# A change to a kernel

A Trainium2 kernel in raw Bass for eight cores. Each change is traced through the code before it is run; then its result is given, and at the end why.

## The inputs

The reference program's inputs, by name, type and shape, before any split over the cores:

~~~text
x: float32 [8, 256, 128]
ctx_1024: float32 [8, 256, 128]
g_xattn: float32 [2]
g_ffn: float32 [2]
L0_xattn_WK: float32 [128, 128]
L0_xattn_WV: float32 [128, 128]
L0_xattn_WQ: float32 [128, 128]
L0_ffn_w_gate: float32 [512, 128]
L0_ffn_w_up: float32 [512, 128]
L0_ffn_w_down: float32 [128, 512]
L1_xattn_Wq: float32 [128, 128]
L1_xattn_Wkv: float32 [128, 256]
L1_ffn_norm_w: float32 [128]
L1_ffn_wq: float32 [128, 2048]
L1_ffn_keys: float32 [8, 32, 2, 128]
L1_ffn_expert_down: float32 [1024, 128]
L1_ffn_expert_up: float32 [1024, 128]
~~~

## The kernel

This version passes the check below. Parts that the changes do not touch are left out, as marked.

~~~python
from contextlib import ExitStack
import numpy as np
import concourse.bass as bass
from concourse import mybir
F32 = mybir.dt.float32
BF16 = mybir.dt.bfloat16
ALU = mybir.AluOpType
ACT = mybir.ActivationFunctionType
AX = mybir.AxisListType
CORES = 8
P = 128
ROUND = 1.5 * 2.0 ** 23
NEG = -1.0e30
LN_EPS = 1e-5
RMS_EPS = 1e-5
SLACK = 2.0 ** -22
# ... lines 17 to 24 stand in the diff
                  Wq, Wkv, norm_w, wq, keys, expert_down, expert_up, out):
    SEQ, D = x.shape
    T = SEQ // P
    INNER = w_gate.shape[0]
    IC = INNER // P
    HEADS, NK = keys.shape[0], keys.shape[1]
    NE = NK * NK
    EC = NE // P
    HP = HEADS * 2
    PK = 2 * NK
    SIMW = HEADS * PK
    SCALE = 1.0 / float(np.sqrt(D))
    UNITS = T * HEADS
# ... lines 38 to 45 stand in the diff
    NC = NF + NK
    pe_units = [u for u in range(UNITS) if u not in POOL_UNITS]
    chosen = lambda u: SELECTS.index(u) + 1
# ... lines 49 to 51 left out
    with ExitStack() as stack:
        def sb(name, shape, dt=F32):
            return stack.enter_context(nc.sbuf_tensor(name, shape, dt))
        def sem(name):
            return stack.enter_context(nc.semaphore(name))
        ring = [stack.enter_context(nc.psum_tensor(f"ring{i}", [P, NE], F32)) for i in range(2)]
        summed = stack.enter_context(nc.psum_tensor("summed", [P, EC, P], F32))
        work = stack.enter_context(nc.psum_tensor("work", [P, NE], F32))
        bank = [work[:, i * 512:(i + 1) * 512] for i in range(2)]
# ... lines 61 to 68 stand in the diff
        minus_identb = sb("minus_identb", [P, P], BF16)
        ones = sb("ones", [P, P])
        centre = sb("centre", [P, P])
        causal = sb("causal", [P, P], BF16)
        pick_hm = sb("pick_hm", [P, NE], BF16)
        pick_lo = sb("pick_lo", [P, 2, NE], BF16)
# ... lines 75 to 89 left out
        norm_col = sb("norm_col", [P, 1])
# ... lines 91 to 97 left out
        downT = sb("downT", [P, NE])
        up = sb("up", [P, EC, P])
# ... lines 100 to 108 left out
        xs = sb("xs", [P, T, P])
        stats = sb("stats", [P, T, 6])
        mv = sb("mv", [P, T, 2])
        var_eps = sb("var_eps", [P, T])
        rstd = sb("rstd", [P, T])
        xhat = sb("xhat", [P, T, P])
        ctxT = sb("ctxT", [P, SEQ])
        xhatT = sb("xhatT", [P, SEQ])
        xsT = sb("xsT", [P, 2, SEQ])
        kqT = sb("kqT", [P, SEQ])
# ... lines 119 to 124 left out
        gate_rstd = sb("gate_rstd", [P, T])
        probs = sb("probs", [P, T, SEQ])
        probsT = sb("probsT", [P, T, T, P])
# ... lines 128 to 136 stand in the diff
        step = sb("step", [P, T])
        adeq_inv = sb("adeq_inv", [P, T])
        step_down = sb("step_down", [P, T])
        adeq = sb("adeq", [P, 3, T])
        hqT = sb("hqT", [P, SEQ], BF16)
        silu = sb("silu", [P, T, INNER])
        hh = sb("hh", [P, T, INNER])
        hhT = sb("hhT", [P, T, IC, P], BF16)
        xnT = sb("xnT", [P, SEQ])
        hidden = sb("hidden", [P, EC, SEQ])
# ... lines 147 to 153 stand in the diff
        second9 = sb("second9", [P, T, HEADS, 9])
        tail2 = sb("tail2", [P, T, HEADS, NK])
        top_half = sb("top_half", [P, T, HEADS])
        near2 = sb("near2", [P, T, HEADS, 2])
# ... lines 158 to 163 stand in the diff
            "x_in", "ctx_in", "wq0_in", "wk0_in", "v0_in", "kv1_in", "wq1_in", "gates_landed", "gate_in", "up_w_in",
            "down_w_in"))
        keys_landed, experts_in, norm_in, up_in, y_out = map(sem, (
            "keys_landed", "experts_in", "norm_in", "up_in", "y_out"))
        wq_landed = [sem("wq_low_landed"), sem("wq_high_landed")]
        pick_parts, norm_ready = map(sem, ("pick_parts", "norm_ready"))
        pool_const, dve_const, pick_const, gates_mm, gates_ready, w_turned, w_inT_ready, w_qk_mm = map(sem, (
            "pool_const", "dve_const", "pick_const", "gates_mm", "gates_ready", "w_turned", "w_inT_ready", "w_qk_mm"))
        w_qk_ready, abs_summed, abs_mm, w_mean_ready, w_inv_ready, w_rounded, tern_ready, tern_turned = map(sem, (
            "w_qk_ready", "abs_summed", "abs_mm", "w_mean_ready", "w_inv_ready", "w_rounded", "tern_ready",
            "tern_turned"))
        ternT_ready, c_down_ready, keys_turned, keysT_ready, wq_turned, wqT_ready, down_turned = map(sem, (
            "ternT_ready", "c_down_ready", "keys_turned", "keysT_ready", "wq_turned", "wqT_ready", "down_turned"))
        downT_ready, keys_folded, w_folded_ready, w_sim_mm, w_sim_ready = map(sem, (
            "downT_ready", "keys_folded", "w_folded_ready", "w_sim_mm", "w_sim_ready"))
        ln_stats, ln_aggr, ln_eps_added, rstd_ready, xhat_ready, ctx_turned, ctxT_ready, v_mm, v_ready = map(sem, (
            "ln_stats", "ln_aggr", "ln_eps_added", "rstd_ready", "xhat_ready", "ctx_turned", "ctxT_ready", "v_mm",
            "v_ready"))
        xhat_turned, xhatT_ready, kq_mm, kqT_ready, scores_mm, max_found, probs_ready, probs_turned = map(sem, (
            "xhat_turned", "xhatT_ready", "kq_mm", "kqT_ready", "scores_mm", "max_found", "probs_ready",
            "probs_turned"))
        probsT_ready, pv_mm, rinv_ready, rgate_ready, res_ready, centred, amax_ready, floor_sq_ready = map(sem, (
            "probsT_ready", "pv_mm", "rinv_ready", "rgate_ready", "res_ready", "centred", "amax_ready",
            "floor_sq_ready"))
        floor_ready, unit_ready, unit_inv_ready, step_ready, adeq_ready, adeq_inv_ready, floor_up_ready = map(sem, (
            "floor_ready", "unit_ready", "unit_inv_ready", "step_ready", "adeq_ready", "adeq_inv_ready",
# ... lines 190 to 200 stand in the diff
        hidden_mm, hidden_ready, top8_found, tail_ready, cand_ready, tail_added, first_done, first_removed = map(sem, (
            "hidden_mm", "hidden_ready", "top8_found", "tail_ready", "cand_ready", "tail_added", "first_done",
            "first_removed"))
        second_done, top_half_ready, slack_ready, near_ready, theta_ready, pairs_mm, pairs_read, pool_pairs, selected = map(sem, (
            "second_done", "top_half_ready", "slack_ready", "near_ready", "theta_ready", "pairs_mm", "pairs_read", "pool_pairs",
            "selected"))
        head_summed, gw_ready = map(sem, (
            "head_summed", "gw_ready"))
        out_mm, y_ready = map(sem, (
            "out_mm", "y_ready"))
# ... lines 211 to 213 left out
        def flat(t):
            return t.rearrange("p a b -> p (a b)")
        @block.sync
        def _(sp):
# ... lines 218 to 223 left out
            for i, gt in enumerate((g_xattn, g_ffn)):
                sp.dma_start(gates_in[0:1, 2 * i:2 * i + 2], gt.unsqueeze(0)).then_inc(gates_landed, 16)
            sp.dma_start(norm_row[:], norm_w.unsqueeze(0)).then_inc(norm_in, 16)
# ... lines 227 to 230 left out
            for j in range(2):
                sp.dma_start(wq_in[:, j * NE:(j + 1) * NE], wq[:, j * NE:(j + 1) * NE]).then_inc(wq_landed[j], 16)
            sp.dma_start(down_in[:], expert_down.rearrange("(c p) d -> p c d", p=P)).then_inc(experts_in, 16)
            sp.dma_start(up[:], expert_up.rearrange("(c p) d -> p c d", p=P)).then_inc(up_in, 16)
            for t in range(T):
                sp.wait_ge(y_ready, t + 1)
# ... lines 237 to 239 left out
        def _(pool):
            tt = nc.gpsimd.tensor_tensor
            nc.gpsimd.memset(ident[:], 0.0).then_inc(pool_const, 1)
            nc.gpsimd.memset(mhalf[:], -0.5).then_inc(pool_const, 1)
            nc.gpsimd.memset(identb[:], 0.0).then_inc(pool_const, 1)
# ... lines 245 to 252 stand in the diff
            nc.gpsimd.affine_select(out=causal[:], in_=causal[:], compare_op=ALU.is_ge, fill=NEG, base=0,
                                    pattern=[[-1, P]], channel_multiplier=1).then_inc(pool_const, 1)
            def rstd_of(nth):
                pool.wait_ge(ln_eps_added, nth + 1 if nth < 2 else T + 3)
                tt(rstd[:], var_eps[:], mhalf[:], ALU.pow).then_inc(rstd_ready, 1)
            def rstd_of_tile(t):
                pool.wait_ge(ln_eps_added, t + 3)
                tt(rstd[:, t:t + 1], var_eps[:, t:t + 1], mhalf[:, t:t + 1], ALU.pow).then_inc(rstd_ready, 1)
            def pick_rows():
                pool.wait_ge(pick_parts, 5)
                pool.wait_ge(xhat_ready, 1)
# ... lines 264 to 274 stand in the diff
            def candidates(t):
                s1 = sim[:, t, :].rearrange("p (h q k) -> p h q k", q=2, k=NK)[:, :, 0, :]
                tv = top8[:, t].rearrange("p (h q) r -> p h q r", q=2)
                pool.wait_ge(sim_ready, SIM_PARTS[t][-1])
                pool.wait_ge(top8_found, 2 * t + 2)
                last = tt(cand[:, t, :, 0:NK], s1, tv[:, :, 1, 0:1].broadcast_to([P, HEADS, NK]), ALU.add)
                at = NK
                for a, b, c in GRID:
                    shape = [P, HEADS, b - a, c - 1]
                    n = (b - a) * (c - 1)
                    last = tt(cand[:, t, :, at:at + n].rearrange("p h (a c) -> p h a c", c=c - 1),
                              tv[:, :, 1, 1:c].unsqueeze(2).broadcast_to(shape),
                              tv[:, :, 0, a:b].unsqueeze(3).broadcast_to(shape), ALU.add)
                    at += n
                last.then_inc(cand_ready, 1)
            def tail_candidates(t):
                tv = top8[:, t].rearrange("p (h q) r -> p h q r", q=2)
                pool.wait_ge(tail_ready, 2 * t + 2)
                tt(cand[:, t, :, NF:NC], tail2[:, t], tv[:, :, 0, 0:1].broadcast_to([P, HEADS, NK]),
                   ALU.add).then_inc(tail_added, 1)
            def pairs(u):
                t, h = divmod(u, HEADS)
                half = sim[:, t, h * PK:(h + 1) * PK].rearrange("p (q k) -> p q k", q=2)
                tt(weight[:, u, :].rearrange("p (i j) -> p i j", j=NK),
                   half[:, 0, :].unsqueeze(2).broadcast_to([P, NK, NK]),
                   half[:, 1, :].unsqueeze(1).broadcast_to([P, NK, NK]), ALU.add).then_inc(pool_pairs, 1)
            rstd_of(0)
            pick_rows()
            pool.wait_ge(floor_sq_ready, 1)
            tt(floor[:, 0, :], floor_sq[:], half[:], ALU.pow).then_inc(floor_ready, 1)
# ... lines 305 to 325 stand in the diff
            def keep_warm(times, to):
                for _ in range(times):
                    mm(to, warm_in[:], warm_in[:], start=True, stop=True, skip_group_check=True)
            spare_sum = summed[:, 7, :]
            spare_value = ring[1][:, 512:512 + P]
            spare_fold = bank[0][:, 384:512]
            def fold(layer):
                pe.wait_ge(w_inT_ready, layer + 1)
                mm(ring[1][:, layer * P:(layer + 1) * P], w_inT[:, 2 * layer, :], w_inT[:, 2 * layer + 1, :],
# ... lines 335 to 340 left out
            def turn_xhat():
                pe.wait_ge(xhat_ready, 1)
# ... lines 343 to 345 left out
            def turn_xs(layer, t):
                pe.wait_ge(res_ready, (layer + 1) * T + t + 1)
                turn(ring[0][:, t * 512:t * 512 + P], xs[:, t, :], ident[:]).then_inc(xs_turned, 1)
            def project(layer):
                pe.wait_ge(w_qk_ready, 1)
                pe.wait_ge(xhatT_ready, 1)
                mm(ring[0][:, 512:512 + SEQ], w_qk[:, 0, :], xhatT[:], start=True, stop=True).then_inc(kq_mm, 1)
            def project_tile(t):
                pe.wait_ge(w_qk_ready, 2)
                pe.wait_ge(xsT_ready, t + 1)
                mm(ring[0][:, t * 512 + P:t * 512 + 2 * P], w_qk[:, 1, :], xsT[:, 0, t * P:(t + 1) * P],
                   start=True, stop=True).then_inc(kq_mm, 1)
            def scores(q):
# ... lines 359 to 361 left out
                mm(scored[0][q][:, q * P:n], identb[:], causal[:], start=False, stop=True).then_inc(scores_mm, 1)
# ... lines 363 to 396 left out
            def gate_and_up(t):
                for i, done in ((0, gate_mm), (1, up_mm)):
                    if t == 0:
                        pe.wait_ge(ternT_ready, i + 1)
                    mm(ring[t][:, i * INNER:(i + 1) * INNER], hqT[:, t * P:(t + 1) * P], ffn_ternT[:, i, :],
                       start=True, stop=True).then_inc(done, 1)
            def turn_hidden(t):
                pe.wait_ge(hh_rounded, t + 1)
# ... lines 405 to 407 left out
                last.then_inc(hh_turned, 1)
            def contract(t):
                pe.wait_ge(silu_ready, T)
                pe.wait_ge(hhT_ready, t + 1)
                for c in range(IC):
                    last = mm(ring[1][:, t * 512:t * 512 + P], hhT[:, t, c, :],
                              ffn_ternT[:, 2, c * P:(c + 1) * P], start=(c == 0), stop=(c == IC - 1))
                last.then_inc(down_mm, 1)
            def turn_down(j):
                pe.wait_ge(experts_in, 16)
                for i in range(4):
                    last = turn(summed[:, 4 * j + i, :], down_in[:, 4 * j + i, :], ident[:])
# ... lines 420 to 426 stand in the diff
            pe.wait_ge(wq0_in, 16)
            turn(bank[0][:, P:2 * P], w_in[:, 1, :], ident[:]).then_inc(w_turned, 1)
            pe.wait_ge(ctx_in, 16)
            for t in range(T):
                last = turn(bank[1][:, t * P:(t + 1) * P], cin[:, t, :], ident[:])
            last.then_inc(ctx_turned, 1)
            keep_warm(6, spare_sum)
            fold(0)
            keep_warm(8, spare_sum)
# ... lines 436 to 447 left out
            mm(ring[0][:, 4:5], norm_row[0:1, :], ones[0:1, 0:1], start=True, stop=True).then_inc(gates_mm, 1)
            pe.wait_ge(abs_summed, 2)
            mm(ring[1][:, 0:2], ones[:], w_abs[:, 0:2], start=True, stop=True).then_inc(abs_mm, 1)
# ... lines 451 to 455 left out
            turn(ring[0][:, 512 + P:512 + 2 * P], w_kv1[:, 0:P], ident[:]).then_inc(w_turned, 1)
# ... lines 457 to 515 left out
            mm(ring[1][:, 512:512 + SIMW], centre[:], w_folded[:], start=True, stop=True).then_inc(w_sim_mm, 1)
# ... lines 517 to 521 left out
            keep_warm(10, spare_fold)
            turn_xs(1, 0)
            turn_probs(1, 1)
# ... lines 525 to 665 stand in the diff
        @block.scalar
        def _(act):
            cp = lambda o, i: nc.scalar.activation(o, i, ACT.Copy)
            def load_table(function):
                nc.scalar.activation(table_probe[:], minus_round[:], function)
# ... lines 671 to 673 left out
            load_table(ACT.Exp)
            def fold(layer):
                act.wait_ge(w_qk_mm, layer + 1)
                nc.scalar.activation(w_qk[:, layer, :], ring[1][:, layer * P:(layer + 1) * P], ACT.Copy,
                                     scale=SCALE).then_inc(w_qk_ready, 1)
            def turned_xhat():
                act.wait_ge(xhat_turned, 1)
                cp(xhatT[:], ring[0][:, 0:SEQ]).then_inc(xhatT_ready, 1)
            def turned_xs(layer, t):
                act.wait_ge(xs_turned, layer * T + t + 1)
                cp(xsT[:, layer, t * P:(t + 1) * P], ring[0][:, t * 512:t * 512 + P]).then_inc(xsT_ready, 1)
            def project(layer):
                act.wait_ge(kq_mm, 1)
                cp(kqT[:], ring[0][:, 512:512 + SEQ]).then_inc(kqT_ready, 1)
            def project_tile(t):
                act.wait_ge(kq_mm, t + 2)
                cp(kqT[:, t * P:(t + 1) * P], ring[0][:, t * 512 + P:t * 512 + 2 * P]).then_inc(kqT_ready, 1)
            def values(layer):
                act.wait_ge(v_mm, layer + 1)
                cp(flat(v[:, layer]), ring[1][:, 512 + layer * SEQ:512 + (layer + 1) * SEQ]).then_inc(v_ready, 1)
            def exponential(layer, q):
                width = len(key_tiles(layer, q)) * P
                if layer == 0:
                    act.wait_ge(max_found, q + 1)
                    nc.scalar.activation(probs[:, q, 0:width], scored[layer][q][:, 0:width], ACT.Exp,
                                         bias=nmax[:, q:q + 1], accum_out=rowsum[:, q:q + 1]).then_inc(probs_ready, 1)
                else:
                    act.wait_ge(max_scaled, q + 1)
                    nc.scalar.activation(probs[:, q, 0:width], scored[layer][q][:, 0:width], ACT.Exp,
                                         bias=nmax_scaled[:, q:q + 1], scale=rstd[:, q:q + 1],
# ... lines 704 to 708 left out
            def ternary(i, ps):
                act.wait_ge(tern_turned, i + 1)
                nc.scalar.activation(ffn_ternT[:, i, :], ps, ACT.Identity,
                                     bias=minus_round[:, 0:1]).then_inc(ternT_ready, 1)
# ... lines 713 to 715 left out
            def silu_of(t):
                act.wait_ge(gate_mm, t + 1)
                nc.scalar.activation(silu[:, t, :], ring[t][:, 0:INNER], ACT.Silu,
                                     scale=adeq[:, 0, t:t + 1]).then_inc(silu_ready, 1)
# ... lines 720 to 733 left out
            cp(norm_col[:], ring[0][:, 4:5]).then_inc(norm_ready, 1)
            act.wait_ge(w_turned, 2)
            cp(flat(w_inT[:, 2:4, :]), ring[0][:, 512:512 + SEQ]).then_inc(w_inT_ready, 1)
# ... lines 737 to 742 left out
            cp(keysT[:].rearrange("p a q d -> p (a q d)"), bank[1]).then_inc(keysT_ready, 1)
            turned_wq(0, flat(summed[:]))
            turned_wq(1, ring[1][:])
            def turned_down(j):
                act.wait_ge(down_turned, j + 1)
                cp(downT[:, j * 512:(j + 1) * 512], flat(summed[:, 4 * j:4 * j + 4, :])).then_inc(downT_ready, 1)
# ... lines 749 to 755 left out
            act.wait_ge(hh_turned, 1)
            nc.scalar.activation(flat(hhT[:, 0]), ring[0][:, 0:512], ACT.Identity,
                                 bias=minus_round[:, 0:1]).then_inc(hhT_ready, 1)
            turned_xs(0, 0)
            project_tile(0)
            act.wait_ge(keys_folded, EC)
            nc.scalar.activation(w_folded[:], bank[0], ACT.Copy, scale=norm_col[:, 0:1]).then_inc(w_folded_ready, 1)
            turned_xs(0, 1)
            exponential(1, 0)
            project_tile(1)
            turned_probs(1, 0)
# ... lines 767 to 776 stand in the diff
                        act.wait_ge(sim_mm, j + 1)
                        cp(sim[:, 0, j * SIMW // 2:(j + 1) * SIMW // 2], first_sim[:, j]).then_inc(sim_ready, 1)
# ... lines 779 to 849 stand in the diff
            tsc = nc.vector.tensor_scalar
            stt = nc.vector.scalar_tensor_tensor
            nc.vector.memset(ones[:], 1.0).then_inc(dve_const, 1)
# ... lines 853 to 859 stand in the diff
            nc.vector.tensor_reduce(pick_half[:], ident[:].rearrange("p (a q k) -> p q a k", a=2, q=2), AX.XY,
                                    ALU.add).then_inc(pick_parts, 1)
            nc.vector.tensor_reduce(pick_low[:], ident[:].rearrange("p (a k) -> p a k", a=2), AX.X,
# ... lines 863 to 867 left out
            def statistics(nth):
                dve.wait_ge(ln_stats, (nth + 1) * T)
                carry(nth)
                for t in range(T):
                    nc.vector.bn_aggr(mv[:, t, :], stats[:, t, :]).then_inc(ln_aggr, 1)
                dve.wait_ge(ln_aggr, (nth + 1) * T)
                if nth == 3:
                    tsc(var_eps[:], mv[:, :, 1], 1.0 + RMS_EPS, LN_EPS * RMS_EPS, ALU.mult,
                        ALU.add).then_inc(ln_eps_added, 1)
                else:
                    if nth == 1:
                        tsc(floor_sq[:], mv[:, :, 1], MIN_STEP ** 2, MIN_STEP ** 2 * LN_EPS, ALU.mult,
                            ALU.add).then_inc(floor_sq_ready, 1)
                    tsc(var_eps[:], mv[:, :, 1], LN_EPS, None, ALU.add).then_inc(ln_eps_added, 1)
            def normalise(nth, src):
                dve.wait_ge(rstd_ready, nth + 1)
                for t in range(T):
                    i = tsc(xhat[:, t, :], src[:, t, :], mv[:, t, 0:1], rstd[:, t:t + 1], ALU.subtract, ALU.mult)
                i.then_inc(xhat_ready, 1)
            def statistics_of_tile(t):
                dve.wait_ge(ln_stats, 2 * T + t + 1)
                nc.vector.bn_aggr(mv[:, t, :], stats[:, t, :]).then_inc(ln_aggr, 1)
                dve.wait_ge(ln_aggr, 2 * T + t + 1)
                tsc(var_eps[:, t:t + 1], mv[:, t, 1:2], LN_EPS, None, ALU.add).then_inc(ln_eps_added, 1)
# ... lines 892 to 1112 left out
            def threshold(t):
                dve.wait_ge(near_ready, t + 1)
                nc.vector.tensor_reduce(theta[:, t, :], near2[:, t], AX.X, ALU.max).then_inc(theta_ready, 1)
            def select(u):
# ... lines 1117 to 1151 stand in the diff
            first_round(0, 0)
            first_round(0, 1)
            without_first(0, 0)
            without_first(0, 1)
            second_round(0, 0)
# ... lines 1157 to 1163 stand in the diff
            first_round(1, 0)
            first_round(1, 1)
            without_first(1, 0)
# ... lines 1167 to 1180 stand in the diff
            finish(1)
_TOKENS = ['x', 'ctx_1024']
_WEIGHTS = ['g_xattn', 'g_ffn', 'L0_xattn_WK', 'L0_xattn_WV', 'L0_xattn_WQ', 'L0_ffn_w_gate',
# ... lines 1184 to 1203 left out
~~~

## The check

Each version is built for the chip and then run in the instruction-level simulator with its race detector on. The run must end, and the outputs must be finite and agree with the reference within bounds. A version can fail by a data race, a semaphore race, a deadlock, NaN or inf, wrong values, a read of memory that it has not written, or a refusal by the build. The simulator fills memory that was never written with NaN and refuses most reads of bytes that still belong to an earlier tile.

## Change 1, to the kernel above

~~~diff
--- before.py
+++ after.py
@@ -17,8 +17,10 @@
 QMAX = 127.0
 MIN_MAX = 1e-5
 MIN_STEP = MIN_MAX / QMAX
-POOL_UNITS = (0, 1, 8, 9, 10, 11)
-SELECTS = (2, 3, 4, 5, 6, 7, 0, 1) + tuple(range(8, 16))
+POOL_UNITS = (0, 1, 2, 3, 8, 9)
+MASKED = (2, 3, 8, 9)
+SELECTS = (0, 1, 4, 5, 6, 7, 10, 11, 12, 13, 14, 15)
+SUM_ORDER = ((0, 1, 4, 5, 6, 7, 2, 3), (10, 11, 8, 12, 13, 9, 14, 15))
 WARM_START = 22
 WARM_WEIGHTS = 6
 def flamingo_core(nc, x, ctx_1024, g_xattn, g_ffn, WK, WV, WQ, w_gate, w_up, w_down,
@@ -38,8 +40,9 @@
     HALF = HEADS // 2
     heads = lambda j: range(j * HALF, (j + 1) * HALF)
     SIM_PARTS = ((1, 2), (3, 3))
-    SPLIT_PARTS = ((0, 1), (1,))
-    SLOTS = HALF + HALF // 2
+    SPLIT_FROM = (4, 2)
+    SPLIT = [HEADS - n for n in SPLIT_FROM]
+    SLOTS = max(SPLIT) + max(SPLIT) // 2
     LN_COUNT = 4
     GRID = [(0, 1, 8), (1, 2, 8), (2, 4, 5), (4, 8, 3)]
     NF = NK + sum((b - a) * (c - 1) for a, b, c in GRID)
@@ -61,8 +64,12 @@
         scored = [bank, [bank[1], ring[1][:, 0:512]]]
         first_sim = work.rearrange("p (b c) -> p b c", b=2)[:, :, 0:SIMW // 2]
         second_sim = ring[1][:, 0:SIMW]
-        second_half = ring[1][:, SIMW // 2:SIMW]
-        slots = [ring[0][:], work[:], ring[1][:]]
+        flat_summed = summed.rearrange("p c t -> p (c t)")
+        rest = [bank[1][:, 0:SIMW // 2], ring[1][:, SPLIT_FROM[1] * PK:SIMW]]
+        turned_xn = ring[1][:, 512:512 + SEQ]
+        slots = {4: work[:], 5: ring[1][:], 6: ring[0][:], 7: work[:], 10: ring[1][:], 11: ring[0][:],
+                 12: flat_summed, 13: ring[1][:], 14: ring[0][:], 15: flat_summed}
+        projected = [work[:, 0:P], ring[0][:, 0:P]]
         sums = [summed, work.rearrange("p (c t) -> p c t", t=P)]
         ident = sb("ident", [P, P])
         identb = sb("identb", [P, P], BF16)
@@ -128,9 +135,6 @@
         amax = sb("amax", [P, T])
         floor_sq = sb("floor_sq", [P, T])
         half = sb("half", [P, T])
-        minus_one = sb("minus_one", [P, T])
-        minus_rstd = sb("minus_rstd", [P, T])
-        offset = sb("offset", [P, T])
         floor = sb("floor", [P, 2, T])
         unit = sb("unit", [P, 2, T])
         unit_inv = sb("unit_inv", [P, 2, T])
@@ -147,7 +151,7 @@
         sim = sb("sim", [P, T, SIMW])
         sim_hm = sb("sim_hm", [P, T, HEADS, 2, PK], BF16)
         sim_lo = sb("sim_lo", [P, T, HEADS, PK], BF16)
-        splitT = sb("splitT", [P, T, 2, SLOTS, P], BF16)
+        splitT = sb("splitT", [P, T, SLOTS, P], BF16)
         top8 = sb("top8", [P, T, HP, 8])
         cand = sb("cand", [P, T, HEADS, NC])
         first8 = sb("first8", [P, T, HEADS, 8])
@@ -158,6 +162,8 @@
         theta = sb("theta", [P, T, HEADS])
         warm_in = sb("warm_in", [P, P], BF16)
         weight = sb("weight", [P, UNITS, NE])
+        mask = sb("mask", [P, 2, NE])
+        minus_theta = sb("minus_theta", [P, HEADS])
         gw = sb("gw", [P, T, EC, P])
         y = sb("y", [P, T, P])
         x_in, ctx_in, wq0_in, wk0_in, v0_in, kv1_in, wq1_in, gates_landed, gate_in, up_w_in, down_w_in = map(sem, (
@@ -190,11 +196,13 @@
             "floor_up_ready"))
         step_down_ready, hq_rounded, hq_turned, hqT_ready, gate_mm, up_mm, silu_ready, hh_ready = map(sem, (
             "step_down_ready", "hq_rounded", "hq_turned", "hqT_ready", "gate_mm", "up_mm", "silu_ready", "hh_ready"))
-        hh_rounded, hh_turned, hhT_ready, down_mm, xs_turned, xsT_ready, max_scaled, minus_rstd_ready = map(sem, (
+        hh_rounded, hh_turned, hhT_ready, down_mm, xs_turned, xsT_ready, max_scaled, xn_centred = map(sem, (
             "hh_rounded", "hh_turned", "hhT_ready", "down_mm", "xs_turned", "xsT_ready", "max_scaled",
-            "minus_rstd_ready"))
-        offset_ready, gate_rstd_ready, xn_turned, xnT_ready = map(sem, (
-            "offset_ready", "gate_rstd_ready", "xn_turned", "xnT_ready"))
+            "xn_centred"))
+        gate_rstd_ready, xn_turned, xnT_ready = map(sem, (
+            "gate_rstd_ready", "xn_turned", "xnT_ready"))
+        minus_theta_ready, mask_above, mask_ready, pool_selected = map(sem, (
+            "minus_theta_ready", "mask_above", "mask_ready", "pool_selected"))
         sim_mm, sim_hi_ready, sim_ready, rest_mm, mid_ready, low_mm, lo_ready, split_turned, splitT_ready = map(sem, (
             "sim_mm", "sim_hi_ready", "sim_ready", "rest_mm", "mid_ready", "low_mm", "lo_ready", "split_turned",
             "splitT_ready"))
@@ -245,8 +253,7 @@
             nc.gpsimd.memset(causal[:], 0.0).then_inc(pool_const, 1)
             nc.gpsimd.memset(minus_identb[:], 0.0).then_inc(pool_const, 1)
             nc.gpsimd.memset(half[:], 0.5).then_inc(pool_const, 1)
-            nc.gpsimd.memset(minus_one[:], -1.0).then_inc(pool_const, 1)
-            pool.wait_ge(pool_const, 7)
+            pool.wait_ge(pool_const, 6)
             for t, value in ((ident, 1.0), (identb, 1.0), (minus_identb, -1.0)):
                 nc.gpsimd.affine_select(out=t[:], in_=t[:], compare_op=ALU.not_equal, fill=value, base=0,
                                         pattern=[[-1, P]], channel_multiplier=1).then_inc(pool_const, 1)
@@ -264,11 +271,11 @@
                 tt(pick_hm[:].rearrange("p (i j) -> p i j", j=NK),
                    pick_one[:, 0, :].unsqueeze(2).broadcast_to([P, NK, NK]),
                    pick_one[:, 1, :].unsqueeze(1).broadcast_to([P, NK, NK]), ALU.add).then_inc(pick_const, 1)
-            def norm_offset():
+            def normalise():
                 pool.wait_ge(rstd_ready, T + 3)
-                tt(minus_rstd[:], rstd[:], minus_one[:], ALU.mult).then_inc(minus_rstd_ready, 1)
-                pool.wait_ge(minus_rstd_ready, 1)
-                tt(offset[:], mv[:, :, 0], minus_rstd[:], ALU.mult).then_inc(offset_ready, 1)
+                tt(xhat[:], xs[:], mv[:, :, 0:1].broadcast_to([P, T, P]), ALU.subtract).then_inc(xn_centred, 1)
+                pool.wait_ge(xn_centred, 1)
+                tt(xhat[:], xhat[:], rstd[:].unsqueeze(2).broadcast_to([P, T, P]), ALU.mult).then_inc(xhat_ready, 1)
             def gate_scale():
                 pool.wait_ge(gates_ready, 1)
                 tt(gate_rstd[:], rstd[:], gates[:, 3:4].broadcast_to([P, T]), ALU.mult).then_inc(gate_rstd_ready, 1)
@@ -305,21 +312,27 @@
             rstd_of(1)
             for t in range(T):
                 rstd_of_tile(t)
+            def masked(u):
+                n = MASKED.index(u)
+                pool.wait_ge(mask_ready, n + 1)
+                tt(weight[:, u, :], weight[:, u, :], mask[:, n % 2, :], ALU.mult).then_inc(pool_selected, 1)
             candidates(0)
+            rstd_of(3)
+            normalise()
             tail_candidates(0)
-            rstd_of(3)
-            norm_offset()
-            gate_scale()
             pairs(0)
             pairs(1)
-            pool.wait_ge(sim_ready, SIM_PARTS[1][0])
+            candidates(1)
+            gate_scale()
+            pairs(2)
+            pairs(3)
+            masked(2)
+            tail_candidates(1)
+            masked(3)
             pairs(8)
             pairs(9)
-            candidates(1)
-            pairs(10)
-            pool.wait_ge(selected, HEADS)
-            pairs(11)
-            tail_candidates(1)
+            masked(8)
+            masked(9)
         @block.tensor
         def _(pe):
             mm, turn = nc.tensor.matmul, nc.tensor.transpose
@@ -420,7 +433,7 @@
                 last.then_inc(down_turned, 1)
             pe.wait_ge(dve_const, 3)
             keep_warm(WARM_START, spare_sum)
-            pe.wait_ge(pool_const, 11)
+            pe.wait_ge(pool_const, 10)
             pe.wait_ge(wk0_in, 16)
             turn(bank[0][:, 0:P], w_in[:, 0, :], ident[:])
             keep_warm(4, spare_sum)
@@ -525,141 +538,129 @@
             pe.wait_ge(w_sim_ready, 1)
             keep_warm(5, spare_fold)
             pe.wait_ge(xsT_ready, T + 1)
+            def less(t, part, ready, done):
+                pe.wait_ge(ready, t + 1)
+                mm(rest[t], minus_identb[:], part[:, SPLIT_FROM[t]:HEADS, :], start=False, stop=True,
+                   skip_group_check=True).then_inc(done, 1)
+            def turn_split(t):
+                pe.wait_ge(lo_ready, t + 1)
+                sT = flat_summed.bitcast(BF16)
+                for i in range(SPLIT[t]):
+                    turn(sT[:, i * P:(i + 1) * P],
+                         sim_hm[:, t, SPLIT_FROM[t] + i, :, :].rearrange("p a s -> p (a s)"), identb[:])
+                for i in range(SPLIT[t] // 2):
+                    h, slot = SPLIT_FROM[t] + 2 * i, SPLIT[t] + i
+                    last = turn(sT[:, slot * P:(slot + 1) * P],
+                                sim_lo[:, t, h:h + 2, :].rearrange("p a s -> p (a s)"), identb[:])
+                last.then_inc(split_turned, 1)
+            def pairs(u):
+                t, h = divmod(u, HEADS)
+                i = h - SPLIT_FROM[t]
+                s = slots[u]
+                pe.wait_ge(splitT_ready, t + 1)
+                for k in range(NE // 512):
+                    mm(s[:, k * 512:(k + 1) * 512], splitT[:, t, i, :], pick_hm[:, k * 512:(k + 1) * 512],
+                       start=True, stop=False)
+                for k in range(NE // 512):
+                    last = mm(s[:, k * 512:(k + 1) * 512], splitT[:, t, SPLIT[t] + i // 2, :],
+                              pick_lo[:, h % 2, k * 512:(k + 1) * 512], start=False, stop=True)
+                last.then_inc(pairs_mm, 1)
+            def sum_head(u):
+                t = u // HEADS
+                at = SUM_ORDER[t].index(u)
+                if u in MASKED:
+                    pe.wait_ge(pool_selected, MASKED.index(u) + 1)
+                else:
+                    pe.wait_ge(selected, chosen(u))
+                for c in range(EC):
+                    last = mm(sums[t][:, c, :], weight[:, u, c * P:(c + 1) * P], ident[:],
+                              start=(at == 0 and c % 4 == 0), stop=(at == HEADS - 1 and c % 4 == 3),
+                              is_transpose=True, skip_group_check=True)
+                    if u == UNITS - 1 and c == EC // 2 - 1:
+                        last.then_inc(head_summed, 1)
+                        pe.wait_ge(selected, len(SELECTS) + 1)
+                last.then_inc(head_summed, 1)
+            def project_out(t):
+                for c in range(EC):
+                    if c % 2 == 0:
+                        pe.wait_ge(gw_ready, 1 if t == 0 else 2 + c // 2)
+                    last = mm(projected[t], gw[:, t, c, :], up[:, c, :], start=(c == 0), stop=(c == EC - 1))
+                last.then_inc(out_mm, 1)
+            def turn_xn():
+                pe.wait_ge(xhat_ready, 2)
+                for t in range(T):
+                    last = turn(turned_xn[:, t * P:(t + 1) * P], xhat[:, t, :], ident[:])
+                last.then_inc(xn_turned, 1)
+            def hidden_units(n):
+                if n == 0:
+                    pe.wait_ge(xnT_ready, 1)
+                elif n >= 2:
+                    pe.wait_ge(hidden_ready, n - 1)
+                for k in range(2):
+                    c = 2 * n + k
+                    at = n % 2 * 512 + k * SEQ
+                    last = mm(ring[0][:, at:at + SEQ], downT[:, c * P:(c + 1) * P], xnT[:], start=True, stop=True)
+                last.then_inc(hidden_mm, 1)
             for j in range(2):
                 mm(first_sim[:, j], xsT[:, 1, 0:P], w_sim[:, j * SIMW // 2:(j + 1) * SIMW // 2], start=True,
                    stop=True).then_inc(sim_mm, 1)
             attend(1, 1)
-            keep_warm(13, spare_value)
+            less(0, sim_hm[:, 0, :, 0, :], sim_hi_ready, rest_mm)
+            keep_warm(10, spare_value)
             turn_xs(1, 1)
-            keep_warm(7, spare_value)
+            less(0, sim_hm[:, 0, :, 1, :], mid_ready, low_mm)
+            keep_warm(5, spare_value)
             pe.wait_ge(xsT_ready, T + 2)
             mm(second_sim, xsT[:, 1, P:2 * P], w_sim[:], start=True, stop=True).then_inc(sim_mm, 1)
-            def less(t, part, ready, done):
-                pe.wait_ge(ready, t + 1)
-                if t == 0:
-                    for j in range(2):
-                        last = mm(first_sim[:, j], minus_identb[:], part[:, j * HALF:(j + 1) * HALF, :], start=False,
-                                  stop=True,
-                                  skip_group_check=True)
-                else:
-                    last = mm(second_half, minus_identb[:], part[:, HALF:HEADS, :], start=False, stop=True,
-                              skip_group_check=True)
-                last.then_inc(done, 1)
-            def turn_split(t, to):
-                pe.wait_ge(lo_ready, t + 1)
-                sT = to.bitcast(BF16)
-                for j in SPLIT_PARTS[t]:
-                    slot = lambda i: sT[:, j * NE + i * P:j * NE + (i + 1) * P]
-                    for i in range(HALF):
-                        turn(slot(i), sim_hm[:, t, j * HALF + i, :, :].rearrange("p a s -> p (a s)"), identb[:])
-                    for i in range(HALF // 2):
-                        h = j * HALF + 2 * i
-                        last = turn(slot(HALF + i), sim_lo[:, t, h:h + 2, :].rearrange("p a s -> p (a s)"), identb[:])
-                    last.then_inc(split_turned, 1)
-            def pairs(u):
-                t, h = divmod(u, HEADS)
-                n = pe_units.index(u)
-                j, i = divmod(h, HALF)
-                if t == 0:
-                    s = slots[n % 3]
-                    pe.wait_ge(splitT_ready, j + 1)
-                    if n == 2:
-                        pe.wait_ge(lo_ready, T)
-                    if n >= 3:
-                        pe.wait_ge(selected, chosen(pe_units[n - 3]))
-                else:
-                    s = ring[n % 2][:]
-                    pe.wait_ge(splitT_ready, 3)
-                    if u < 14:
-                        pe.wait_ge(selected, chosen((5, 7)[n % 2]))
-                    else:
-                        pe.wait_ge(pairs_read, n - 1)
-                for k in range(NE // 512):
-                    mm(s[:, k * 512:(k + 1) * 512], splitT[:, t, j, i, :], pick_hm[:, k * 512:(k + 1) * 512],
-                       start=True, stop=False)
-                for k in range(NE // 512):
-                    last = mm(s[:, k * 512:(k + 1) * 512], splitT[:, t, j, HALF + i // 2, :],
-                              pick_lo[:, h % 2, k * 512:(k + 1) * 512], start=False, stop=True)
-                last.then_inc(pairs_mm, 1)
-            def sum_head(u):
-                t, h = divmod(u, HEADS)
-                pe.wait_ge(selected, chosen(u))
-                if u == HEADS:
-                    pe.wait_ge(hidden_ready, EC // 4)
-                first, final = chosen(u) % HEADS == 1, chosen(u) % HEADS == 0
-                for c in range(EC):
-                    last = mm(sums[t][:, c, :], weight[:, u, c * P:(c + 1) * P], ident[:],
-                              start=(first and c % 4 == 0), stop=(final and c % 4 == 3),
-                              is_transpose=True, skip_group_check=True)
-                    if u == UNITS - 1 and c == EC // 2 - 1:
-                        last.then_inc(head_summed, 1)
-                        pe.wait_ge(selected, UNITS + 1)
-                last.then_inc(head_summed, 1)
-            def project_out(t):
-                pe.wait_ge(pairs_read, len(pe_units))
-                for c in range(EC):
-                    if c % 2 == 0:
-                        pe.wait_ge(gw_ready, 1 if t == 0 else 2 + c // 2)
-                    last = mm(ring[t][:, 0:P], gw[:, t, c, :], up[:, c, :], start=(c == 0), stop=(c == EC - 1))
-                last.then_inc(out_mm, 1)
-            def turn_xn():
-                pe.wait_ge(xhat_ready, 2)
-                pe.wait_ge(selected, chosen(6))
-                for t in range(T):
-                    last = turn(work[:, t * P:(t + 1) * P], xhat[:, t, :], ident[:])
-                last.then_inc(xn_turned, 1)
-            def hidden_units(n):
-                if n == 0:
-                    pe.wait_ge(xnT_ready, 1)
-                else:
-                    pe.wait_ge(hidden_ready, n)
-                for k in range(4):
-                    c = 4 * n + k
-                    last = mm(work[:, k * SEQ:(k + 1) * SEQ], downT[:, c * P:(c + 1) * P], xnT[:], start=True,
-                              stop=True)
-                last.then_inc(hidden_mm, 1)
-            less(0, sim_hm[:, 0, :, 0, :], sim_hi_ready, rest_mm)
-            keep_warm(13, spare_value)
-            less(0, sim_hm[:, 0, :, 1, :], mid_ready, low_mm)
-            less(1, sim_hm[:, 1, :, 0, :], sim_hi_ready, rest_mm)
-            keep_warm(9, spare_value)
-            turn_split(0, flat(summed[:]))
-            less(1, sim_hm[:, 1, :, 1, :], mid_ready, low_mm)
+            turn_split(0)
+            keep_warm(12, spare_value)
             pe.wait_ge(pick_const, 3)
             pe.wait_ge(up_in, 16)
-            keep_warm(10, ring[0][:, 0:P])
-            pairs(2)
-            pairs(3)
-            pe.wait_ge(splitT_ready, 2)
-            turn_split(1, flat(summed[:]))
             pairs(4)
-            pe.wait_ge(splitT_ready, 3)
-            keep_warm(24, spare_sum)
+            less(1, sim_hm[:, 1, :, 0, :], sim_hi_ready, rest_mm)
+            turn_xn()
+            less(1, sim_hm[:, 1, :, 1, :], mid_ready, low_mm)
+            keep_warm(8, ring[0][:, 0:P])
+            hidden_units(0)
+            turn_split(1)
+            hidden_units(1)
+            pe.wait_ge(lo_ready, T)
             pairs(5)
-            sum_head(2)
+            hidden_units(2)
+            hidden_units(3)
+            keep_warm(10, ring[0][:, 512:512 + P])
+            pe.wait_ge(hidden_ready, EC // 2)
             pairs(6)
-            sum_head(3)
+            pe.wait_ge(splitT_ready, T)
+            sum_head(0)
+            sum_head(1)
+            pe.wait_ge(selected, chosen(4))
             pairs(7)
             sum_head(4)
+            pe.wait_ge(selected, chosen(5))
+            pairs(10)
             sum_head(5)
-            turn_xn()
+            pe.wait_ge(selected, chosen(6))
+            pairs(11)
             sum_head(6)
-            hidden_units(0)
+            sum_head(7)
+            sum_head(2)
+            sum_head(3)
+            project_out(0)
             pairs(12)
-            sum_head(7)
-            hidden_units(1)
+            pe.wait_ge(selected, chosen(10))
             pairs(13)
-            sum_head(0)
+            pe.wait_ge(y_ready, 1)
+            sum_head(10)
+            pe.wait_ge(selected, chosen(11))
             pairs(14)
-            sum_head(1)
+            sum_head(11)
+            sum_head(8)
+            pe.wait_ge(selected, chosen(12))
             pairs(15)
-            sum_head(8)
-            sum_head(9)
-            project_out(0)
-            sum_head(10)
-            sum_head(11)
             sum_head(12)
             sum_head(13)
+            sum_head(9)
             sum_head(14)
             sum_head(15)
             project_out(1)
@@ -767,10 +768,6 @@
             exponential(1, 1)
             turned_xs(1, 0)
             turned_probs(1, 1)
-            def in_psum(t):
-                if t == 0:
-                    return first_sim.rearrange("p b (h s) -> p b h s", s=PK)
-                return second_sim.rearrange("p (h s) -> p h s", s=PK)
             def scores_of(t):
                 if t == 0:
                     for j in range(2):
@@ -779,71 +776,77 @@
                 else:
                     act.wait_ge(sim_mm, 3)
                     cp(sim[:, 1, :], second_sim).then_inc(sim_ready, 1)
-            def part_of(t, scores):
-                if t == 0:
-                    return scores.rearrange("p (b h) s -> p b h s", b=2)
-                return scores[:, HALF:HEADS, :]
             def rest_of(t):
-                return in_psum(t) if t == 0 else second_half.rearrange("p (h s) -> p h s", s=PK)
+                return rest[t].rearrange("p (h s) -> p h s", s=PK)
             def high_of(t):
-                cp(part_of(t, sim_hm[:, t, :, 0, :]), rest_of(t)).then_inc(sim_hi_ready, 1)
+                cp(sim_hm[:, t, SPLIT_FROM[t]:HEADS, 0, :], rest_of(t)).then_inc(sim_hi_ready, 1)
             def mid_of(t):
                 act.wait_ge(rest_mm, t + 1)
-                cp(part_of(t, sim_hm[:, t, :, 1, :]), rest_of(t)).then_inc(mid_ready, 1)
+                cp(sim_hm[:, t, SPLIT_FROM[t]:HEADS, 1, :], rest_of(t)).then_inc(mid_ready, 1)
             def low_of(t):
                 act.wait_ge(low_mm, t + 1)
-                cp(part_of(t, sim_lo[:, t]), rest_of(t)).then_inc(lo_ready, 1)
+                cp(sim_lo[:, t, SPLIT_FROM[t]:HEADS, :], rest_of(t)).then_inc(lo_ready, 1)
             def slack_of(t):
                 act.wait_ge(top_half_ready, t + 1)
                 nc.scalar.activation(second9[:, t, :, 8], top_half[:, t], ACT.Copy,
                                      scale=-SLACK).then_inc(slack_ready, 1)
             def hidden_units(n):
                 act.wait_ge(hidden_mm, n + 1)
-                nc.scalar.activation(hidden[:, 4 * n:4 * n + 4, :].rearrange("p c t -> p (c t)"), work[:],
-                                     ACT.Gelu).then_inc(hidden_ready, 1)
-            def read_split(t, ps):
-                for j in SPLIT_PARTS[t]:
-                    act.wait_ge(split_turned, 2 * t + (j if t == 0 else 0) + 1)
-                    cp(flat(splitT[:, t, j]),
-                       ps.bitcast(BF16)[:, j * NE:j * NE + SLOTS * P]).then_inc(splitT_ready, 1)
+                nc.scalar.activation(hidden[:, 2 * n:2 * n + 2, :].rearrange("p c t -> p (c t)"),
+                                     ring[0][:, n % 2 * 512:(n % 2 + 1) * 512], ACT.Gelu).then_inc(hidden_ready, 1)
+            def read_split(t):
+                act.wait_ge(split_turned, t + 1)
+                n = SPLIT[t] + SPLIT[t] // 2
+                cp(flat(splitT[:, t, 0:n]), flat_summed.bitcast(BF16)[:, 0:n * P]).then_inc(splitT_ready, 1)
             def read_pairs(u):
-                n = pe_units.index(u)
-                act.wait_ge(pairs_mm, n + 1)
-                cp(weight[:, u, :], slots[n % 3] if u < HEADS else ring[n % 2][:]).then_inc(pairs_read, 1)
-            def normalise():
-                act.wait_ge(offset_ready, 1)
-                for t in range(T):
-                    last = nc.scalar.activation(xhat[:, t, :], xs[:, t, :], ACT.Identity, bias=offset[:, t:t + 1],
-                                                scale=rstd[:, t:t + 1])
-                last.then_inc(xhat_ready, 1)
+                act.wait_ge(pairs_mm, pe_units.index(u) + 1)
+                cp(weight[:, u, :], slots[u]).then_inc(pairs_read, 1)
             def normalised():
                 act.wait_ge(xn_turned, 1)
-                nc.scalar.activation(xnT[:], work[:, 0:SEQ], ACT.Copy, scale=norm_col[:, 0:1]).then_inc(xnT_ready, 1)
+                nc.scalar.activation(xnT[:], turned_xn, ACT.Copy, scale=norm_col[:, 0:1]).then_inc(xnT_ready, 1)
+            def below():
+                act.wait_ge(theta_ready, 1)
+                nc.scalar.activation(minus_theta[:], theta[:, 0, :], ACT.Copy, scale=-1.0).then_inc(minus_theta_ready, 1)
+            def above_of(u):
+                n = MASKED.index(u)
+                act.wait_ge(pool_pairs, POOL_UNITS.index(u) + 1)
+                act.wait_ge(minus_theta_ready, 1)
+                nc.scalar.activation(mask[:, n % 2, :], weight[:, u, :], ACT.Relu,
+                                     bias=minus_theta[:, u:u + 1]).then_inc(mask_above, 1)
+            def sign_of(u):
+                n = MASKED.index(u)
+                act.wait_ge(mask_above, n + 1)
+                nc.scalar.activation(mask[:, n % 2, :], mask[:, n % 2, :], ACT.Sign).then_inc(mask_ready, 1)
             scores_of(0)
             high_of(0)
+            mid_of(0)
             turned_xs(1, 1)
-            mid_of(0)
+            low_of(0)
+            load_table(ACT.Gelu)
             scores_of(1)
+            read_split(0)
             high_of(1)
-            low_of(0)
+            slack_of(0)
+            read_pairs(4)
             mid_of(1)
-            read_split(0, flat(summed[:]))
+            normalised()
             low_of(1)
-            slack_of(0)
-            read_pairs(2)
-            read_split(1, flat(summed[:]))
-            read_pairs(3)
+            hidden_units(0)
+            read_split(1)
+            hidden_units(1)
+            read_pairs(5)
+            hidden_units(2)
+            hidden_units(3)
             slack_of(1)
-            read_pairs(4)
-            normalise()
-            load_table(ACT.Gelu)
-            for u in range(5, 8):
-                read_pairs(u)
-            normalised()
-            hidden_units(0)
-            read_pairs(12)
-            hidden_units(1)
-            for u in range(13, 16):
+            read_pairs(6)
+            below()
+            above_of(2)
+            read_pairs(7)
+            sign_of(2)
+            above_of(3)
+            read_pairs(10)
+            sign_of(3)
+            for u in range(11, 16):
                 read_pairs(u)
         @block.vector
         def _(dve):
@@ -853,7 +856,7 @@
             nc.vector.memset(minus_round[:], -ROUND).then_inc(dve_const, 1)
             nc.vector.memset(warm_in[:], 1.0).then_inc(dve_const, 1)
             nc.vector.memset(near2[:], 1e-37)
-            dve.wait_ge(pool_const, 11)
+            dve.wait_ge(pool_const, 10)
             tsc(centre[:], ident[:], 1.0 / P, None, ALU.subtract).then_inc(dve_const, 1)
             nc.vector.tensor_reduce(pick_col[:], ident[:].rearrange("p (b k) -> p k b", k=NK), AX.X,
                                     ALU.add).then_inc(pick_parts, 1)
@@ -1117,35 +1120,41 @@
                 t, h = divmod(u, HEADS)
                 w = weight[:, u, :]
                 if u in pe_units:
-                    n = pe_units.index(u)
-                    dve.wait_ge(pairs_read, n + 1)
+                    dve.wait_ge(pairs_read, pe_units.index(u) + 1)
                 else:
                     dve.wait_ge(pool_pairs, POOL_UNITS.index(u) + 1)
                 dve.wait_ge(theta_ready, t + 1)
-                source = slots[n % 3] if u in pe_units and t == 0 else w
+                source = slots[u] if u in pe_units else w
                 for part in [slice(0, NE)] if u < UNITS - 1 else [slice(0, NE // 2), slice(NE // 2, NE)]:
                     stt(w[:, part], source[:, part], theta[:, t, h:h + 1], w[:, part], ALU.is_ge,
                         ALU.mult).then_inc(selected, 1)
+            def mask_of(u):
+                t, h = divmod(u, HEADS)
+                dve.wait_ge(pool_pairs, POOL_UNITS.index(u) + 1)
+                dve.wait_ge(theta_ready, t + 1)
+                dve.wait_ge(pool_selected, MASKED.index(u) - 1)
+                tsc(mask[:, MASKED.index(u) % 2, :], weight[:, u, :], theta[:, t, h:h + 1], None,
+                    ALU.is_ge).then_inc(mask_ready, 1)
             def weigh(t, j):
                 parts = 1 if t == 0 else 4
                 part = slice(j * EC // parts, (j + 1) * EC // parts)
-                dve.wait_ge(hidden_ready, EC // 4)
+                dve.wait_ge(hidden_ready, EC // 2)
                 dve.wait_ge(head_summed, HEADS if t == 0 else UNITS + j // 2)
                 nc.vector.tensor_tensor(gw[:, t, part], sums[t][:, part], hidden[:, part, t * P:(t + 1) * P],
                                         ALU.mult).then_inc(gw_ready, 1)
             def finish(t):
                 dve.wait_ge(gate_rstd_ready, 1)
                 dve.wait_ge(out_mm, t + 1)
-                stt(y[:, t, :], ring[t][:, 0:P], gate_rstd[:, t:t + 1], xs[:, t, :], ALU.mult,
+                stt(y[:, t, :], projected[t], gate_rstd[:, t:t + 1], xs[:, t, :], ALU.mult,
                     ALU.add).then_inc(y_ready, 1)
             best_halves(0, 0)
             residual(1, 1, xs)
             residual_sum(2, 1)
             best_halves(0, 1)
             best_half(0)
+            statistics(3)
             tails(0, 0)
             tails(0, 1)
-            statistics(3)
             best_halves(1, 0)
             best_halves(1, 1)
             best_half(1)
@@ -1157,7 +1166,7 @@
             second_round(0, 1)
             near(0)
             threshold(0)
-            for u in SELECTS[0:8]:
+            for u in SELECTS[0:6]:
                 select(u)
             tails(1, 0)
             tails(1, 1)
@@ -1167,14 +1176,14 @@
             without_first(1, 1)
             second_round(1, 0)
             second_round(1, 1)
+            weigh(0, 0)
             near(1)
             threshold(1)
-            select(8)
-            weigh(0, 0)
-            for u in range(9, 13):
-                select(u)
+            mask_of(8)
+            mask_of(9)
+            select(10)
             finish(0)
-            for u in range(13, 16):
+            for u in range(11, 16):
                 select(u)
             for j in range(4):
                 weigh(1, j)
~~~

### Trace

1. Hunks in order.
- Constants: `POOL_UNITS`, `MASKED`, `SELECTS` (12 entries) and `SUM_ORDER`.
- `SPLIT_FROM=(4,2)`, `SPLIT=[4,6]`, `SLOTS=9`.
- PSUM views: `rest`, `turned_xn` (ring[1] columns 512:768), a `slots` dict, `projected`.
- SBUF: three small tiles go, `splitT` is reshaped, `mask` and `minus_theta` are new.
- Semaphores: `xn_centred`, `minus_theta_ready`, `mask_above`, `mask_ready`, `pool_selected` replace two.
- Pool: one memset fewer, `normalise` moved here, `masked`, new order.
- PE: `pool_const` 10, new `less`, `turn_split`, `pairs`, `sum_head`, `hidden_units`, new order.
- ACT: hidden units by two chunks, `below`, `above_of`, `sign_of`, new order.
- DVE: `pool_const` 10, `mask_of`, new order of selects, `weigh`, `finish`.

2. Constants: `pool_const` gets 6 memsets, 3 `affine_select` and one causal select, so 10. That matches both waits of 10. With NE = 1024, `pe_units` = 4,5,6,7,10..15. PE issues pairs in that order, and ACT reads 4,5,6,7,10 and then `range(11, 16)`. The `pairs_mm` counts agree.

3. SBUF growth: `mask` adds 2·1024·4 = 8192 bytes, `minus_theta` adds 32, and `splitT` falls from 6144 to 4608. The total cannot be formed from the printed lines.

4. Split indices. For t=0, `rest[0]` is bank[1] columns 0:256, which is heads 4..7. `part[:, 4:8, :]` is also 256 columns. For t=1, `rest[1]` is ring[1] columns 128:512, heads 2..7, 384 columns on both sides. `turn_split(1)` fills bf16 slots 0..8, ending at column 1152 of 2048. A slot is 256 bytes, so none crosses a bank. Unit 15 has i=5: high slot 5, low slot 6+2=8, `pick_lo[:, 1]`, and slot 8 holds heads 6 and 7. Right.

5. Do later `start=True` writes clear the bits that `less` relies on? The Trainium skill's PSUM page says such a write clears a whole bank over its quadrants. After `second_sim`, the PE writes before `less(1, ...)` go to summed, ring[1] 512:640 (the other bank), work and, through `turn_xn`, ring[1] 512:768. Bank 0 of ring[1] is untouched. For t=0, the printed writes after `first_sim` go to ring[1]'s upper bank and ring[0]; `attend` is left out but stood in the same place before. Closed on the printed lines.

6. Is summed free for `turn_split(1)`? `pairs(4)` waited `splitT_ready` 1, so ACT has read the first split. `sum_head(0)` comes after `pe.wait_ge(splitT_ready, T)`. Closed.

7. Is ring[1] free for `pairs(5)`? `hidden_units(0)` waited `xnT_ready` 1, which follows the read of `turned_xn`, and `pe.wait_ge(lo_ready, T)` covers the scores part. Work for `pairs(4)`: `splitT_ready` 1 is incremented behind ACT's reads of `first_sim`. Closed.

8. Hidden units on ring[0]. Each call writes two 256-column chunks from `at = n % 2 * 512 + k * SEQ`.
- n=0: columns 0:512, after `xnT_ready` 1.
- n=1: columns 512:1024. The old reader there, `turned_xs(1, 1)`, is covered by the wait `xsT_ready, T + 2`.
- n=2: columns 0:512, after `hidden_ready` 1.
- n=3: columns 512:1024, after `hidden_ready` 2; increments `hidden_mm` to 4.
ACT's `hidden_units(3)` waits `hidden_mm` 4 and then reads `ring[0][:, 512:1024]` with Gelu.

9. What does PE do after n=3? The next lines are `keep_warm(10, ring[0][:, 512:512 + P])` and only then `pe.wait_ge(hidden_ready, EC // 2)`. EC is 8, so that wait is for 4. `keep_warm` has no wait and each of its ten matmuls has `start=True`. They write columns 512:640, inside the 512:768 chunk c=6 that ACT still has to read. Does something else order them? At this point PE has only waited for `hidden_ready` 2, that is, for n=0 and n=1. ACT cannot begin its read before `hidden_mm` reaches 4, and that increment sits on the matmul directly in front of the warm-up ones. The warm-up writes and the ACT read are unordered. They also share one bank, which the PSUM page calls a collision between two engines. No schedule gains an ordering edge.

10. Could the warm-up bank be meant as the idle one? Index 3 % 2 is 1, so bank 1 of ring[0] is the one in use; bank 0 holds n=2, which may also still be unread. The earlier `keep_warm(8, ring[0][:, 0:P])` stands before `hidden_units(0)` and harms nothing. Step 9 stands.

11. Remaining PE slots. `pairs(6)` on ring[0] follows `hidden_ready` 4. `pairs(7)` on work follows chosen(4)=3. `pairs(10)` on ring[1] follows chosen(5)=4. `pairs(11)` on ring[0] follows chosen(6)=5. `project_out(0)` on work follows `sum_head(7)`. `pairs(12)` on summed follows `gw_ready` 1. `sum_head(10)` on work follows `y_ready` 1. `pairs(15)` follows chosen(12)=9. Closed.

12. Sum order: the issued heads 0,1,4,5,6,7,2,3 and 10,11,8,12,13,9,14,15 match `SUM_ORDER`, so starts and stops fall on the first and last. `selected` reaches 13, which equals `len(SELECTS) + 1`.

13. `mask_ready` has two producers, ACT (twice) and DVE (twice). Can `mask_of(8)` satisfy Pool's wait for 2 in place of `sign_of(3)`? `mask_of(8)` waits `pool_pairs` 5, incremented by Pool's `pairs(8)`, which is issued after `masked(3)` has passed its wait for 2. It cannot. The reuse of mask buffer 0 waits `pool_selected` 1, buffer 1 waits 2. Closed.

14. Deadlock? Pool's `masked(2)` needs ACT `sign_of(2)`, behind `read_pairs(7)`; PE `pairs(7)` needs `selected` 3; DVE gives that before `tails(1, 0)`. `weigh(0, 0)` needs `sum_head(3)`, which needs `masked(3)`, behind `tail_candidates(1)`; DVE runs `tails(1, ...)` earlier. ACT `mid_of(1)` needs `less(1, ...)`, which stands in front of `turn_xn`, so no cycle through `xhat_ready`. The run gets to step 9.

15. Weighing: the splits, slots, masks and counts close. The ten warm-up matmuls write live, unread hidden-unit results with no wait between, on every schedule. The values of chunk 6 would be spoiled as well, but the detector meets the unordered PE write and ACT read first. The forecast is a data race on ring[0]'s second bank.

Verdict before the run: it fails with a data race (chance of passing: 3 in 100).

### Result

The version failed with a data race.

~~~text
PsumBankConflict: PSUM bank conflict (core 0): Activation READ(ring0) and the earlier PE WRITE(ring0) both use PSUM bank 1, partitions 0-31, and nothing orders them: the earlier instruction is PE instruction #314 and engine Activation is only synchronized with PE instructions through #304.
Prior Instruction I-553 :  PE Matmult out=[dt.float32@ring0_set+512:[[1024, 128], [1, 128]]] in=[dt.bfloat16@warm_in_set:[[128, 128], [1, 128]], dt.bfloat16@warm_in_set:[[128, 128], [1, 128]]] start_tensor_calc=True stop_tensor_calc=True tile_size=(128, 128) tile_position=(0, 0) 
Current Instruction I-890 : ACT Activation out=[dt.float32@hidden_set+1536:[[2048, 128], [1, 512]]] in=[dt.float32@ring0_set+512:[[1024, 128], [1, 512]], 0, 1, 0] func=ActivationFunctionType.Gelu  update:S[hidden_ready]++1
~~~

## Trying a fix

Step 9 found it. PE #314 is the last of the ten matmuls of `keep_warm(10, ring[0][:, 512:512 + P])`; Activation, synchronized through #304, reads `ring0` from 512 in `hidden_units(3)`. The repair moves the existing wait for `hidden_ready` 4 in front; no other PSUM bank is free then.

~~~diff
--- before.py
+++ after.py
@@ -629,6 +629,6 @@
             hidden_units(2)
             hidden_units(3)
+            pe.wait_ge(hidden_ready, EC // 2)
             keep_warm(10, ring[0][:, 512:512 + P])
-            pe.wait_ge(hidden_ready, EC // 2)
             pairs(6)
             pe.wait_ge(splitT_ready, T)
~~~

With `hidden_ready` at 4, Activation has read both banks of `ring[0]`, so the warm-up writes meet no live data, and `pairs(6)` follows them in PE order. No count or space total changes. ACT reaches `hidden_units(3)` without needing `pairs(6)`, so the earlier wait adds no cycle. The remaining risk is a second fault behind the first, in the new masks, the `slots` reuse or left-out readers; the printed waits close on a recount. Chance of passing: 83 in 100.

The patched version passed the check.

The run confirms that moving one wait is enough in the simulator; the patched version was not run on a chip. It cures the fault and gives up the warm-up's overlap with ACT's last hidden reads. "no other PSUM bank is free then" is false: `read_split(1)` precedes ACT's `hidden_units(1)`, so `hidden_ready` 2 already frees `summed`. Warming `spare_sum` there is another possible mend.

## Why change 1 failed

The rule comes from the message and the Trainium skill's PSUM page: two engines on one bank and quadrant need an ordering. Before the change, the hidden units used `work` with no warm-up on it from then on, and the 24 warm-up matmuls wrote `spare_sum` after `pe.wait_ge(splitT_ready, 3)`.

On a chip. The harm comes when the accesses overlap. The same page reports an error status and wrong data for colliding reads, and warm-up products could also overwrite the first half of chunk 6, columns 512:640, before ACT reads it. Neither was run on a chip.

The trace in hindsight. The forecast was right, by the right cause. Step 9 decided it, step 8 supplied the columns, and step 10 ruled out the idle-bank reading; all three hold. Recounted: 10 for `pool_const`, 9 slots, `chosen(12)` 9, `selected` 13 and `pool_pairs` 5 all hold.

Step 5 leaned on the left-out body of `attend`, and step 3 left the SBUF total open. The patched version keeps those lines, so its pass settles both for the simulator, along with the doubts on slots, masks, sum order and deadlock in steps 6, 7 and 11 to 14. Step 15's spoiled values for chunk 6 are possible but were not observed, since the detector stopped first. No second fault showed.

To carry over. When warm-up matmuls are placed, take their PSUM bank and find the PE wait in front of them that covers the last use of that bank by another engine. A wait placed just after the warm-up covers nothing for it.
